# A change to a kernel

A Trainium2 kernel in raw Bass. Each change is traced through the code before it is run; then its result is given, and at the end why.

## The inputs

From the reference program:

~~~python
kernel_name = 'mk_decoder_preln_d1_seqx_r8_a07ee6'
~~~

The reference program's inputs, by name, type and shape:

~~~text
x: float32 [16, 128, 128]
ctx_1024: float32 [16, 128, 128]
fside_BxSxS2_0: float32 [16, 128, 128]
mask_BxS2_ik0: int32 [16, 128]
L0_attn_w_qkvb: float32 [3088, 128]
L0_attn_w_o: float32 [128, 1024]
L0_attn_ln_g: float32 [128]
L0_attn_ln_b: float32 [128]
L0_xattn_WQ_w: float32 [128, 128]
L0_xattn_WQ_b: float32 [128]
L0_xattn_WK_w: float32 [128, 128]
L0_xattn_WK_b: float32 [128]
L0_xattn_WV_w: float32 [128, 128]
L0_xattn_WV_b: float32 [128]
L0_xattn_WO_w: float32 [128, 128]
L0_xattn_WO_b: float32 [128]
L0_ffn_w_gate: float32 [512, 128]
L0_ffn_w_up: float32 [512, 128]
L0_ffn_w_down: float32 [128, 512]
~~~

## The kernel

This version passes the check below. Parts that the changes do not touch are left out, as marked.

~~~python
from contextlib import ExitStack
import concourse.bass as bass
import numpy as np
from concourse import mybir
ALU = mybir.AluOpType
ACT = mybir.ActivationFunctionType
AX_X = mybir.AxisListType.X
F32 = mybir.dt.float32
BF16 = mybir.dt.bfloat16
I32 = mybir.dt.int32
P = 128
T = 16
NB = 128
D = 128
H = 16
DH = 64
HC = 4
NC = H // HC
NP = HC // 2
# ... lines 20 to 25 left out
BT = B4 * T
KBW = B4 * 2 * T1
# ... lines 28 to 33 left out
FF = 512
LN_EPS = 1e-5
# ... lines 36 to 38 left out
ROUND = 12582912.0
def psum_uses():
    uses = [("xT", g) for g in range(4)] + [("beta",)]
    for c in range(NC + 1):
        if c < NC:
            uses += [("qk", c, n, p, a) for n in range(4) for p in range(NP) for a in range(2)]
        else:
            uses += [("xk", n) for n in range(4)]
        if c >= 1:
# ... lines 48 to 60 stand in the diff
def decoder_layer(nc, x, ctxT, fside, mask, maskT, wk, wq, wv, wbeta, wo, ln_g, ln_b,
                  xwq, xwk, xwv, xwo, xbq, xbk, xbv, xbo, wgate, wup, wdown, ident, sel, tri, out):
    USE = psum_uses()
    with ExitStack() as stack:
        def sb(name, shape, dt=F32):
            return stack.enter_context(nc.sbuf_tensor(name, shape, dt))
        def ps(name, shape):
            return stack.enter_context(nc.psum_tensor(name, shape, F32))
        def sem(name):
            return stack.enter_context(nc.semaphore(name))
        gram_dram = nc.dram_tensor("gram_scratch", (NC, 2, NB, T, RUN), F32, kind="Internal").ap()
        mem_dram = nc.dram_tensor("mem_scratch", (NC, NB, T, HC * T), F32, kind="Internal").ap()
        xs = sb("xs", [P, T, D])
        xn = sb("xn", [P, T, D])
# ... lines 75 to 82 left out
        xwq_s = sb("xwq_s", [P, D])
        xwk_s = sb("xwk_s", [P, D])
        xwv_s = sb("xwv_s", [P, D])
        xwo_s = sb("xwo_s", [P, D])
# ... lines 87 to 93 stand in the diff
        ones = sb("ones", [P, P])
        half = sb("half", [P, 4])
        stats = sb("stats", [P, T, 6])
        mv = sb("mv", [P, T, 2])
        rstd = sb("rstd", [P, T])
# ... lines 99 to 102 left out
        Kb = ra_[:, 0:8192].rearrange("p (t j k) -> p t j k", t=T, j=4)
        bias_s = ra_[:, 8192:10240].rearrange("p (t k) -> p t k", t=T)
        mrow = sb("mrow", [P, T, P])[:, :, :]
        ex = sb("ex", [P, 2, 512])
        rl = sb("rl", [P, 2, 512])
# ... lines 108 to 111 left out
        am = sb("am", [P, T, HC, T])
        tmp = sb("tmp", [P, 4 * 64])
        small = sb("small", [P, 8, T, HC])
        V = sb("V", [P, NG, HC * DH])
        mb = sb("mb", [P, NG, B8, HC * T])
        ot = sb("ot", [P, NP, T, NB])
        mb_flat = mb[:, :, :, :].rearrange("p a b c -> p (a b c)")
        QP = [ot[:, 0, :, :], ot[:, 1, :, :]] + [
            mb_flat[:, 2048 * k:2048 * k + 2048].rearrange("p (t q) -> p t q", t=T) for k in (1, 2)]
        pt = mb_flat[:, 0:2048].rearrange("p (j n) -> p j n", j=4)
        vp = V[:, :, :].rearrange("p a b -> p (a b)").rearrange("p (u h f) -> p u h f", u=2, h=H)
        tt = arena[:, 0:2 * H * P].rearrange("p (a h k) -> p a h k", a=2, h=H)
        pen = tt[:, 1, :, :]
        mx = sb("mx", [P, 2, H])
        rs = sb("rs", [P, 2, H])
        rden = sb("rden", [P, 2, H])
# ... lines 128 to 151 stand in the diff
        wqk_in = sem("wqk_in")
        w_in = sem("w_in")
        id_in = sem("id_in")
        c_in = sem("c_in")
        xw_in = sem("xw_in")
# ... lines 157 to 162 stand in the diff
        pool_step = sem("pool_step")
        ones_set = sem("ones_set")
        xn_ready = sem("xn_ready")
        var_ready = sem("var_ready")
        var_eps = sem("var_eps")
        rstd_ready = sem("rstd_ready")
# ... lines 169 to 179 left out
        apply_full = sem("apply_full")
# ... lines 181 to 185 left out
        s_full = sem("s_full")
        s_max = sem("s_max")
        t_exp = sem("t_exp")
        pt_full = sem("pt_full")
        pt_ev = [sem("pt_ev0"), sem("pt_ev1")]
        p_norm = sem("p_norm")
        rden_ready = sem("rden_ready")
# ... lines 193 to 207 stand in the diff
                    .rearrange("p q (b h s) -> p q b h s", b=B4, h=2)[:, :, :, e, :])
        def gram_copy(m, p, piece):
            q0, nq = PIECES[piece]
            g = 3 * (NP * m + p) + piece
            return (DG[:, m % 2, q0:q0 + nq, :, 2 * p:2 * p + 2, :].rearrange("p q b h s -> p (q b) (h s)"),
                    pg[:, g % 4, 0:nq * KBW].rearrange("p (r w) -> p r w", w=2 * T1))
        def drained(eng, use):
            eng.wait_ge(pj_free[USE[use] % 2], USE[use] // 2 + 1)
        def filled(eng, use):
            eng.wait_ge(pj_full, USE[use] + 1)
        block = stack.enter_context(nc.Block())
        @block.sync
        def _(sp):
            x_v = x.rearrange("t b d -> b t d")
            for g in range(4):
                sp.dma_start(xs[:, 4 * g:4 * g + 4, :], x_v[:, 4 * g:4 * g + 4, :]).then_inc(x_in[g], 16)
            sp.dma_start(id_s[:, :], ident).then_inc(id_in, 16)
# ... lines 225 to 230 stand in the diff
                         row_broadcast(tri, 2 * T * T)).then_inc(c_in, 16)
            for n, r in enumerate((ln_g, ln_b, xbv, xbo)):
                sp.dma_start(rows[:, n, :], row_broadcast(r, D)).then_inc(c_in, 16)
            sp.dma_start(cols[:, 0:1], xbq).then_inc(c_in, 16)
            sp.dma_start(cols[:, 1:2], xbk).then_inc(c_in, 16)
            sp.dma_start(sel_s[:, :], sel).then_inc(c_in, 16)
# ... lines 237 to 252 left out
            for c in range(NC):
# ... lines 254 to 272 left out
                if c == NC - 1:
                    filled(sp, ("qk", NC - 1, 3, NP - 1, 1))
                    sp.dma_start(ctx_s, ctxT).then_inc(ctx_in, 16)
                    sp.dma_start(bias_s, fside.rearrange("t q k -> q t k")).then_inc(bias_in, 16)
# ... lines 277 to 290 stand in the diff
        def _(pe):
            def take(use):
                n = USE[use]
                if n >= 2:
                    pe.wait_ge(pj_free[n % 2], n // 2)
                return bank(use)
# ... lines 297 to 356 left out
            def project_out(c):
                pe.wait_ge(apply_ev, 4 * NP * (c + 1))
                for g in range(4):
                    o = take(("wo", c, g))
                    for j in range(4):
                        for p in range(NP):
                            mm = nc.tensor.matmul(o[:, 128 * j:128 * j + 128], ot[:, p, 4 * g + j, :],
                                                  wo_s[:, NP * c + p, :], start=(p == 0), stop=(p == NP - 1))
                    mm.then_inc(pj_full, 1)
            for c in range(NC + 1):
                if c < NC:
                    units = [(n, p) for n in range(4) for p in range(NP)]
                    project_qk(c, *units[0])
                    for u, unit in enumerate(units):
# ... lines 371 to 376 stand in the diff
                    for n in range(4):
                        nc.tensor.matmul(take(("xk", n)), xwk_s[:, :], ctx_s[:, 512 * n:512 * n + 512],
                                         start=True, stop=True).then_inc(pj_full, 1)
# ... lines 380 to 383 left out
            for n in range(4):
# ... lines 385 to 389 left out
                mm.then_inc(pj_full, 1)
            for g in range(4):
                turn_rows("x1T", 1, g)
            for g in range(4):
                drained(pe, ("x1T", g))
                nc.tensor.matmul(take(("xq", g)), xwq_s[:, :], xT[:, 512 * g:512 * g + 512],
# ... lines 396 to 489 stand in the diff
                ins.then_inc(pj_free[USE[use] % 2], 1)
            for g in range(4):
                filled(act, ("xT", g))
                freed(nc.scalar.activation(
# ... lines 494 to 548 left out
            def place_queries(g):
                drained(act, ("xq", g))
                for j in range(2):
                    nc.scalar.activation(QP[j][:, 4 * g:4 * g + 4, :].rearrange("p t q -> p (t q)"), ex[:, g % 2, :],
# ... lines 553 to 626 stand in the diff
                v = xs[:, 4 * g:4 * g + 4, :]
                nc.gpsimd.tensor_tensor(v, v, rows[:, 1, :].unsqueeze(1).broadcast_to([P, 4, D]),
                                        ALU.add).then_inc(xs_biased, 1)
# ... lines 630 to 652 left out
            for ins in ((pen, mrow, mcol[:, :].unsqueeze(2).broadcast_to([P, T, P]), ALU.mult),
                        (bias_s, bias_s, pen, ALU.mult)):
                nc.gpsimd.tensor_tensor(ins[0], ins[1], ins[2], ins[3]).then_inc(pool_step, 1)
                steps += 1
                pool.wait_ge(pool_step, steps)
            nc.gpsimd.tensor_scalar(pen, pen, -1.0, -NEG, ALU.add, ALU.mult).then_inc(pool_step, 1)
            pool.wait_ge(pool_step, steps + 1)
# ... lines 660 to 668 stand in the diff
            for g in range(4):
                pool.wait_ge(xn_ready, 4 + g + 1)
# ... lines 671 to 684 stand in the diff
            norms = [0]
            def link(ins):
# ... lines 687 to 692 stand in the diff
                link(last)
                for t in range(4 * g, 4 * g + 4):
                    last = nc.vector.bn_aggr(mv[:, t, :], stats[:, t, :])
                last.then_inc(var_ready, 1)
                norms[0] += 1
                return norms[0]
            def normalise(dst, src, g, norm):
                dve.wait_ge(rstd_ready, norm)
                for t in range(4 * g, 4 * g + 4):
                    last = nc.vector.tensor_scalar(dst[:, t, :], src[:, t, :], mv[:, t, 0:1], rstd[:, t:t + 1],
                                                   ALU.subtract, ALU.mult)
                return last
            norm_of = []
            for g in range(5):
                if g < 4:
                    dve.wait_ge(x_in[g], 16)
                    norm_of.append(row_stats(xs, g))
# ... lines 710 to 716 stand in the diff
            link(nc.vector.tensor_scalar(beta[:, :, :], beta[:, :, :], 1.0, None, ALU.add))
            link(nc.vector.reciprocal(beta[:, :, :], beta[:, :, :]))
            def positive_features(c, n, p):
                u = NP * (4 * c + n) + p
# ... lines 721 to 744 left out
            def solve_start(c):
                dve.wait_ge(gh_in, 32 * (c + 1))
                if c >= 1:
                    dve.wait_ge(mt_sent, 16 * c)
                Hh, G = gh[:, 0, :, :, 0:T], gh[:, 1, :, :, 0:T]
                qsum, ksum = gh[:, 0, :, :, T], gh[:, 1, :, :, T]
                be = beta[:, :, HC * c:HC * c + HC]
                sht = "p s h t -> p t h s"
                def tri_of(k):
                    return tri_s[:, k, :, :].unsqueeze(2).broadcast_to(full)
                link(nc.vector.reciprocal(ra, ksum))
                link(nc.vector.tensor_tensor(am[:, :, :, :], tri_of(0), over_t(ra), ALU.mult))
                link(nc.vector.tensor_tensor(gm[:, :, :, :], G, am[:, :, :, :], ALU.mult))
                link(nc.vector.tensor_tensor(am[:, :, :, :], tri_of(1), over_t(ra), ALU.mult))
                link(nc.vector.tensor_tensor(yt[:, :, :, :].rearrange(sht), Hh, am[:, :, :, :], ALU.mult))
                nc.vector.tensor_reduce(kd, gm[:, :, :, :], AX_X, ALU.add)
                link(nc.vector.tensor_reduce(gam, yt[:, :, :, :].rearrange(sht), AX_X, ALU.add))
                if c >= 1:
                    add_projected(c - 1, 0)
                    add_projected(c - 1, 1)
                link(nc.vector.tensor_tensor(kd, kd, ra, ALU.mult))
                link(nc.vector.memset(kd[:, 0, :], 1.0))
                link(nc.vector.tensor_scalar(den, kd, MEM_EPS, None, ALU.add))
                nc.vector.reciprocal(u, den)
                link(nc.vector.scalar_tensor_tensor(out=gam, in0=qsum, scalar=MEM_EPS, in1=gam,
                                                    op0=ALU.mult, op1=ALU.add))
                link(nc.vector.reciprocal(gam, gam))
                nc.vector.tensor_scalar(gam, gam, MEM_SCALE, None, ALU.mult)
                link(nc.vector.tensor_tensor(r1, be, kd, ALU.mult))
                link(nc.vector.tensor_tensor(wm, r1, u, ALU.mult))
                link(nc.vector.tensor_tensor(rho, wm, u, ALU.mult))
                link(nc.vector.tensor_tensor(rho, rho, ra, ALU.mult))
                link(nc.vector.tensor_tensor(gm[:, :, :, :], gm[:, :, :, :],
                                             rho.unsqueeze(3).broadcast_to(full), ALU.mult))
# ... lines 779 to 791 left out
            def copy_values(c):
                for n in range(8):
                    use = ("v", c, n)
                    filled(dve, use)
                    nc.vector.tensor_copy(V[:, 2 * n:2 * n + 2, :].rearrange("p a b -> p (a b)"),
                                          bank(use)).then_inc(pj_free[USE[use] % 2], 1)
            def add_projected(c, g):
                use = ("wo", c, g)
# ... lines 800 to 820 stand in the diff
            solve_end(NC - 1)
            dve.wait_ge(bias_in, 32)
            nc.vector.tensor_scalar(mrow, mrow.bitcast(I32), 0.0, None, ALU.not_equal).then_inc(mask_ready, 1)
            copy_values(NC - 1)
            def attention_stats(g):
                drained(dve, ("wo", NC - 1, g))
# ... lines 827 to 870 left out
            for g in range(4):
# ... lines 872 to 881 left out
                for j in (2, 3):
                    last = nc.vector.tensor_scalar(
                        QP[j][:, 4 * g:4 * g + 4, :].rearrange("p t q -> p (t q)"), ex[:, g % 2, :],
                        sel_s[:, 4 + j:5 + j], None, ALU.mult)
                    last.then_inc(qp_ready[1], 1)
            dve.wait_ge(bias_ready, 1)
# ... lines 888 to 1000 stand in the diff
    a = {n: np.asarray(v) for n, v in inputs.items()}
    w = a["L0_attn_w_qkvb"].reshape(H, 3 * DH + 1, D)
# ... lines 1003 to 1039 left out
    for name, v in host.items():
        v = np.ascontiguousarray(v)
        arrays[f"in_{name}"] = v
        args.append(nc.dram_tensor(f"in_{name}", v.shape, mybir.dt.from_np(v.dtype), kind="ExternalInput").ap())
    args.append(nc.dram_tensor("out_0", (T, NB, D), F32, kind="ExternalOutput").ap())
# ... lines 1045 to 1047 left out
~~~

## The check

Each version is built for the chip and then run in the instruction-level simulator with its race detector on. The run must end, and the outputs must be finite and agree with the reference within bounds. A version can fail by a data race, a semaphore race, a deadlock, NaN or inf, wrong values, a read of memory that it has not written, or a refusal by the build. The simulator fills memory that was never written with NaN and refuses most reads of bytes that still belong to an earlier tile.

## Change 1, to the kernel above

~~~diff
--- before.py
+++ after.py
@@ -48,13 +48,6 @@
             uses += [("v", c - 1, n) for n in range(8)] + [("wo", c - 1, n) for n in range(4)]
     uses += [("xv", n) for n in range(4)]
     uses += [("x1T", g) for g in range(4)] + [("xq", g) for g in range(4)]
-    for i in range(T + 2):
-        if i >= 2:
-            uses.append(("xo", i - 2))
-        if 1 <= i <= T:
-            uses.append(("pv", i - 1))
-    uses += [("x2T", g) for g in range(4)]
-    uses += [("down", t) for t in range(T)]
     return {u: n for n, u in enumerate(uses)}
 def row_broadcast(dram, n):
     return bass.AP(tensor=dram.tensor, offset=0, ap=[[0, P], [1, n]])
@@ -87,7 +80,6 @@
         rows = sb("rows", [P, 4, D])
         cols = sb("cols", [P, 2])
         id_s = sb("id_s", [P, P])
-        id_b = sb("id_b", [P, P], BF16)
         sel_s = sb("sel_s", [P, 8])
         selb = sb("selb", [P, 4])
         tri_s = sb("tri_s", [P, 2, T, T])
@@ -128,24 +120,27 @@
         o2T = sb("o2T", [P, 2, D])
         mcol_i = sb("mcol_i", [P, T], I32)
         mcol = sb("mcol", [P, T])
-        wgu_f = mb_flat[:, 6144:6144 + 2 * FF].rearrange("p (a n) -> p a n", a=2)
-        wd_f = mb_flat[:, 7168:7168 + FF].rearrange("p (a n) -> p a n", a=4)
+        ot_flat = ot[:, :, :, :].rearrange("p a t b -> p (a t b)")
+        wgu_f = ot_flat[:, 0:2 * FF].rearrange("p (a n) -> p a n", a=2)
+        wd_f = ot_flat[:, 2 * FF:3 * FF].rearrange("p (a n) -> p a n", a=4)
         wgu_b = sb("wgu_b", [P, 2, FF], BF16)
         wd_b = sb("wd_b", [P, 4, D], BF16)
         wsum = sb("wsum", [P, 3])
         wmean = sb("wmean", [P, 3])
         wsc = sb("wsc", [P, 3])
-        fq = sb("fq", [P, 6, T])
-        xqb = sb("xqb", [P, 4, D], BF16)
-        xqT = ex[:, :, :].rearrange("p a n -> p (a n)").bitcast(BF16).rearrange("p (t k) -> p t k", t=T)
-        hs = tt[:, 0, :, :].rearrange("p h k -> p (h k)").rearrange("p (a n) -> p a n", n=FF)
-        gs = tt[:, 1, :, :].rearrange("p h k -> p (h k)").rearrange("p (a n) -> p a n", n=FF)
-        hq = rl[:, 0, :].bitcast(BF16).rearrange("p (a n) -> p a n", a=2)
-        hT = rl[:, 1, :].bitcast(BF16).rearrange("p (a n) -> p a n", a=2)
+        wgu2 = sb("wgu2", [P, 1])
+        fq = sb("fq", [P, 4, T])
         hqs = sb("hqs", [P, 2, 4])
+        th = ex
+        hh = rl
+        am_b = am[:, :, :, :].rearrange("p s h t -> p (s h t)").bitcast(BF16)
+        hT = am_b[:, 0:2 * FF].rearrange("p (a n) -> p a n", a=2)
+        xqT = am_b[:, 2 * FF:2 * FF + 2 * P].rearrange("p (a n) -> p a n", a=2)
         pj = ps("pj", [P, 2, 512])
         pg = ps("pg", [P, 4, 512])
         pa = ps("pa", [P, 2, 512])
+        p_pv = pj[:, 0, 0:D]
+        p_xo, p_xT, p_dn = (pj[:, 1, D * k:D * k + D] for k in range(3))
         def bank(use):
             return pj[:, USE[use] % 2, :]
         x_in = [sem(f"x_in{g}") for g in range(4)]
@@ -157,6 +152,7 @@
         ctx_in = sem("ctx_in")
         fw_in = sem("fw_in")
         bias_in = sem("bias_in")
+        wmean_full = sem("wmean_full")
         pj_full = sem("pj_full")
         pj_free = [sem("pj_free0"), sem("pj_free1")]
         dve_step = sem("dve_step")
@@ -193,15 +189,22 @@
         qp_ready = [sem("qp_ready0"), sem("qp_ready1")]
         vp_zero = sem("vp_zero")
         vp_ready = sem("vp_ready")
-        wq_ready = sem("wq_ready")
         wsum_ready = sem("wsum_ready")
-        fx_ready = sem("fx_ready")
+        o2T_ready = sem("o2T_ready")
+        pv_full = sem("pv_full")
+        xo_full = sem("xo_full")
+        xo_added = sem("xo_added")
+        xq_ready = sem("xq_ready")
+        xT_full = sem("xT_full")
+        xT_ready = sem("xT_ready")
         gu_full = sem("gu_full")
-        silu_ready = sem("silu_ready")
         gu_free = sem("gu_free")
+        tanh_ready = sem("tanh_ready")
         hq_ready = sem("hq_ready")
         hT_full = sem("hT_full")
         hT_ready = sem("hT_ready")
+        dn_full = sem("dn_full")
+        dn_added = sem("dn_added")
         out_sent = sem("out_sent")
         def keys_apart(e, slot, q):
             return (KQ[64 * e:64 * e + 64, slot, q, 2 * BT:KQW]
@@ -225,6 +228,9 @@
             sp.dma_start(wb_s[:, :], wbeta).then_inc(wqk_in, 16)
             sp.dma_start(wqk_s[:, :, 0, :], wq).then_inc(wqk_in, 16)
             sp.dma_start(wqk_s[:, :, 1, :], wk).then_inc(wqk_in, 16)
+            sp.dma_start(wgu_f[:, 0, :], wgate).then_inc(fw_in, 16)
+            sp.dma_start(wgu_f[:, 1, :], wup).then_inc(fw_in, 16)
+            sp.dma_start(wd_f[:, :, :], wdown).then_inc(fw_in, 16)
             sp.dma_start(wv_s[:, :], wv).then_inc(w_in, 16)
             sp.dma_start(wo_s[:, :, :], wo).then_inc(w_in, 16)
             sp.dma_start(tri_s[:, :, :, :].rearrange("p a t s -> p (a t s)"),
@@ -277,14 +283,9 @@
                     sp.dma_start(mrow.rearrange("p t k -> p (t k)").bitcast(I32),
                                  row_broadcast(mask, T * NB)).then_inc(bias_in, 16)
             send_matrices(NC - 1)
-            sp.wait_ge(apply_full, 4 * NP * NC)
-            sp.dma_start(wgu_f[:, 0, :], wgate).then_inc(fw_in, 16)
-            sp.dma_start(wgu_f[:, 1, :], wup).then_inc(fw_in, 16)
-            sp.dma_start(wd_f[:, :, :], wdown).then_inc(fw_in, 16)
             out_v = out.rearrange("t b d -> b t d")
             for g in range(4):
-                for t in range(4 * g, 4 * g + 4):
-                    drained(sp, ("down", t))
+                sp.wait_ge(dn_added, 4 * g + 4)
                 sp.dma_start(out_v[:, 4 * g:4 * g + 4, :], xs[:, 4 * g:4 * g + 4, :]).then_inc(out_sent, 16)
             sp.wait_ge(out_sent, 64)
         @block.tensor
@@ -371,6 +372,11 @@
                         if u + 1 < len(units):
                             project_qk(c, *units[u + 1])
                         grams(c, *unit)
+                    if c == 0:
+                        pe.wait_ge(wsum_ready, 1)
+                        pe.wait_ge(ones_set, 2)
+                        nc.tensor.matmul(pa[:, 0, 0:3], ones[:, :], wsum[:, :],
+                                         start=True, stop=True).then_inc(wmean_full, 1)
                 else:
                     pe.wait_ge(ctx_in, 16)
                     pe.wait_ge(xw_in, 64)
@@ -396,94 +402,87 @@
                                  start=True, stop=True).then_inc(pj_full, 1)
             for n in range(4):
                 drained(pe, ("xk", n))
-            for i in range(T + 2):
+            for g in range(4):
+                drained(pe, ("xq", g))
+            for i in range(T + 5):
+                t, tx, tg, td = i - 1, i - 2, i - 3, i - 4
+                here, before = i < T, 1 <= i <= T
                 def scores(j):
-                    if i >= 1:
-                        pe.wait_ge(t_exp, 4 * (i - 1) + j + 1)
-                    nc.tensor.matmul(pg[:, j, :], QP[j][:, i, :], Kb[:, i, :, :],
+                    n = 4 * i + j
+                    if n >= 2:
+                        pe.wait_ge(t_exp, n - 1)
+                    nc.tensor.matmul(pg[:, j % 2, :], QP[j][:, i, :], Kb[:, i, :, :],
                                      start=True, stop=True).then_inc(s_full, 1)
                 def turn_probs(j):
-                    n = 4 * (i - 1) + j
-                    pe.wait_ge(p_norm, n + 1)
-                    if n >= 2:
-                        pe.wait_ge(pt_ev[j % 2], n // 2)
+                    pe.wait_ge(p_norm, 4 * t + j + 1)
+                    if t >= 1 or j >= 2:
+                        pe.wait_ge(pt_ev[j % 2], 2 * t + j // 2)
                     for h in range(4):
                         mm = nc.tensor.transpose(pa[:, j % 2, 128 * h:128 * h + 128],
-                                                 tt[:, (i - 1) % 2, 4 * j + h, :], id_s[:, :])
+                                                 tt[:, t % 2, 4 * j + h, :], id_s[:, :])
                     mm.then_inc(pt_full, 1)
                 def weigh_values(j):
-                    t = i - 1
-                    o = take(("pv", t)) if j == 0 else bank(("pv", t))
-                    pe.wait_ge(pt_ev[j % 2], (4 * t + j) // 2 + 1)
+                    pe.wait_ge(pt_ev[j % 2], 2 * t + j // 2 + 1)
                     for h in range(4 * j, 4 * j + 4):
-                        mm = nc.tensor.matmul(o[:, 0:128], vp[:, t % 2, h, :], pt[:, j, 128 * (h % 4):128 * (h % 4) + 128],
+                        mm = nc.tensor.matmul(p_pv, vp[:, t % 2, h, :], pt[:, j, 128 * (h % 4):128 * (h % 4) + 128],
                                               start=(h == 0), stop=(h == H - 1))
                     return mm
-                here, before = i < T, 1 <= i <= T
                 if here:
                     if i % 4 == 0:
                         for e in range(2):
                             pe.wait_ge(qp_ready[e], 2 * (i // 4 + 1))
                     scores(0)
                     scores(1)
-                if i >= 2:
-                    t = i - 2
-                    o = take(("xo", t))
-                    drained(pe, ("pv", t))
-                    nc.tensor.matmul(o[:, 0:128], o2T[:, t % 2, :], xwo_s[:, :],
-                                     start=True, stop=True).then_inc(pj_full, 1)
+                if 0 <= tx < T:
+                    pe.wait_ge(o2T_ready, tx + 1)
+                    if tx >= 1:
+                        pe.wait_ge(xo_added, tx)
+                    nc.tensor.matmul(p_xo, o2T[:, tx % 2, :], xwo_s[:, :], start=True, stop=True).then_inc(xo_full, 1)
+                if 0 <= tg < T:
+                    pe.wait_ge(xq_ready, tg + 1)
+                    if tg >= 1:
+                        pe.wait_ge(xT_ready, tg)
+                    nc.tensor.transpose(p_xT, xn[:, tg, :], id_s[:, :]).then_inc(xT_full, 1)
                 if before:
                     turn_probs(0)
                     turn_probs(1)
+                if 0 <= tg < T:
+                    pe.wait_ge(xT_ready, tg + 1)
+                    if tg >= 1:
+                        pe.wait_ge(gu_free, tg)
+                    for k in range(2):
+                        mm = nc.tensor.matmul(pg[:, 2 + k, :], xqT[:, tg % 2, :], wgu_b[:, k, :],
+                                              start=True, stop=True)
+                    mm.then_inc(gu_full, 1)
                 if here:
                     scores(2)
                     scores(3)
                 if before:
-                    pe.wait_ge(vp_ready, i)
+                    if t >= 1:
+                        pe.wait_ge(o2T_ready, t)
+                    pe.wait_ge(vp_ready, t + 1)
                     weigh_values(0)
                     turn_probs(2)
                     weigh_values(1)
                     turn_probs(3)
                     weigh_values(2)
-                    weigh_values(3).then_inc(pj_full, 1)
-            pe.wait_ge(wsum_ready, 1)
-            pe.wait_ge(ones_set, 2)
-            nc.tensor.matmul(pg[:, 3, 0:3], ones[:, :], wsum[:, :], start=True, stop=True).then_inc(s_full, 1)
-            pe.wait_ge(wq_ready, 1)
-            for g in range(4):
-                pe.wait_ge(fx_ready, g + 1)
-                o = take(("x2T", g))[:, 0:256].bitcast(BF16)
-                for j in range(4):
-                    mm = nc.tensor.transpose(o[:, 128 * j:128 * j + 128], xqb[:, j, :], id_b[:, :])
-                mm.then_inc(pj_full, 1)
-            for i in range(T + 2):
-                if i < T:
-                    if i % 4 == 0:
-                        drained(pe, ("x2T", i // 4))
-                    if i >= 2:
-                        pe.wait_ge(gu_free, i - 1)
-                    for k in range(2):
-                        mm = nc.tensor.matmul(pg[:, 2 * (i % 2) + k, :], xqT[:, i, :], wgu_b[:, k, :],
-                                              start=True, stop=True)
-                    mm.then_inc(gu_full, 1)
-                if 1 <= i <= T:
-                    t = i - 1
-                    pe.wait_ge(hq_ready, t + 1)
-                    if t >= 2:
-                        pe.wait_ge(hT_ready, t - 1)
-                    o = pa[:, t % 2, 0:256].bitcast(BF16)
+                if 0 <= td < T:
+                    pe.wait_ge(hq_ready, td + 1)
+                    pe.wait_ge(pt_ev[0], 2 * min(t + 1, T))
                     for k in range(4):
-                        mm = nc.tensor.transpose(o[:, 128 * k:128 * k + 128],
-                                                 hq[:, t % 2, 128 * k:128 * k + 128], id_b[:, :])
+                        mm = nc.tensor.transpose(pa[:, 0, 128 * k:128 * k + 128],
+                                                 hh[:, td % 2, 128 * k:128 * k + 128], id_s[:, :])
                     mm.then_inc(hT_full, 1)
-                if i >= 2:
-                    t = i - 2
-                    pe.wait_ge(hT_ready, t + 1)
-                    o = take(("down", t))
+                if before:
+                    weigh_values(3).then_inc(pv_full, 1)
+                if 0 <= td < T:
+                    pe.wait_ge(hT_ready, td + 1)
+                    if td >= 1:
+                        pe.wait_ge(dn_added, td)
                     for k in range(4):
-                        mm = nc.tensor.matmul(o[:, 0:128], hT[:, t % 2, 128 * k:128 * k + 128], wd_b[:, k, :],
+                        mm = nc.tensor.matmul(p_dn, hT[:, td % 2, 128 * k:128 * k + 128], wd_b[:, k, :],
                                               start=(k == 0), stop=(k == 3))
-                    mm.then_inc(pj_full, 1)
+                    mm.then_inc(dn_full, 1)
         @block.scalar
         def _(act):
             def freed(ins, use):
@@ -553,74 +552,71 @@
                                          ACT.Copy, scale=sel_s[:, 4 + j:5 + j]).then_inc(qp_ready[0], 1)
             for g in range(4):
                 place_queries(g)
-            for i in range(T + 2):
+            for i in range(T + 5):
+                t, tg, td = i - 1, i - 3, i - 4
+                here, before = i < T, 1 <= i <= T
                 def exps(j):
                     act.wait_ge(s_max, 4 * i + j + 1)
                     if i >= 2:
                         act.wait_ge(pt_full, 4 * (i - 2) + j + 1)
                     for h in range(4 * j, 4 * j + 4):
                         last = nc.scalar.activation(
-                            tt[:, i % 2, h, :], pg[:, j, 128 * (h % 4):128 * (h % 4) + 128], ACT.Exp,
+                            tt[:, i % 2, h, :], pg[:, j % 2, 128 * (h % 4):128 * (h % 4) + 128], ACT.Exp,
                             bias=mx[:, i % 2, h:h + 1], scale=-1.0, accum_out=rs[:, i % 2, h:h + 1])
                     last.then_inc(t_exp, 1)
                 def copy_probs(j):
-                    t = i - 1
                     act.wait_ge(pt_full, 4 * t + j + 1)
                     if t >= 1:
-                        filled(act, ("pv", t - 1))
+                        act.wait_ge(pv_full, t)
                     nc.scalar.activation(pt[:, j, :], pa[:, 0, :], ACT.Copy).then_inc(pt_ev[0], 1)
-                here, before = i < T, 1 <= i <= T
+                if 0 <= tg < T:
+                    act.wait_ge(xT_full, tg + 1)
+                    if tg >= 2:
+                        act.wait_ge(gu_full, tg - 1)
+                    nc.scalar.activation(xqT[:, tg % 2, :], p_xT, ACT.Copy, bias=-ROUND).then_inc(xT_ready, 1)
                 if here:
                     exps(0)
-                    exps(1)
                 if before:
                     copy_probs(0)
+                if here:
+                    exps(1)
+                if 0 <= tg < T:
+                    act.wait_ge(gu_full, tg + 1)
+                    if tg >= 2:
+                        act.wait_ge(gu_free, tg - 1)
+                    nc.scalar.activation(th[:, tg % 2, :], pg[:, 2, :], ACT.Tanh,
+                                         scale=fq[:, 2, tg:tg + 1]).then_inc(tanh_ready, 1)
                 if here:
                     exps(2)
                 if before:
                     copy_probs(2)
                 if here:
                     exps(3)
+                if 0 <= td < T:
+                    act.wait_ge(hT_full, td + 1)
+                    if td >= 2:
+                        act.wait_ge(dn_full, td - 1)
+                    nc.scalar.activation(hT[:, td % 2, :], pa[:, 0, :], ACT.Copy, bias=-ROUND).then_inc(hT_ready, 1)
                 if before:
-                    t = i - 1
-                    filled(act, ("pv", t))
+                    act.wait_ge(pv_full, t + 1)
                     if t >= 2:
-                        filled(act, ("xo", t - 2))
-                    freed(nc.scalar.activation(o2T[:, t % 2, :], bank(("pv", t))[:, 0:128], ACT.Copy), ("pv", t))
-            for g in range(4):
-                filled(act, ("x2T", g))
-                freed(nc.scalar.activation(xqT[:, 4 * g:4 * g + 4, :].rearrange("p t k -> p (t k)"),
-                                           bank(("x2T", g))[:, 0:256].bitcast(BF16), ACT.Copy), ("x2T", g))
-            for i in range(T + 1):
-                if i < T:
-                    act.wait_ge(gu_full, i + 1)
-                    if i >= 2:
-                        act.wait_ge(gu_free, i - 1)
-                    nc.scalar.activation(gs[:, i % 2, :], pg[:, 2 * (i % 2), :], ACT.Silu,
-                                         scale=fq[:, 2, i:i + 1]).then_inc(silu_ready, 1)
-                if i >= 1:
-                    t = i - 1
-                    act.wait_ge(hT_full, t + 1)
-                    if t >= 2:
-                        filled(act, ("down", t - 2))
-                    nc.scalar.activation(hT[:, t % 2, :], pa[:, t % 2, 0:256].bitcast(BF16),
-                                         ACT.Copy).then_inc(hT_ready, 1)
+                        act.wait_ge(xo_full, t - 1)
+                    nc.scalar.activation(o2T[:, t % 2, :], p_pv, ACT.Copy).then_inc(o2T_ready, 1)
         @block.gpsimd
         def _(pool):
             norms = [0]
-            def inverse_std(groups):
-                for g in groups:
-                    norms[0] += 1
-                    pool.wait_ge(var_ready, norms[0])
-                    r = rstd[:, 4 * g:4 * g + 4]
-                    nc.gpsimd.tensor_scalar(r, mv[:, 4 * g:4 * g + 4, 1], LN_EPS, 1.0,
-                                            ALU.add, ALU.mult).then_inc(var_eps, 1)
-                    pool.wait_ge(var_eps, norms[0])
-                    nc.gpsimd.tensor_tensor(r, r, half[:, :], ALU.pow).then_inc(rstd_ready, 1)
+            def inverse_std(t0, n):
+                norms[0] += 1
+                pool.wait_ge(var_ready, norms[0])
+                r = rstd[:, t0:t0 + n]
+                nc.gpsimd.tensor_scalar(r, mv[:, t0:t0 + n, 1], LN_EPS, 1.0, ALU.add, ALU.mult).then_inc(var_eps, 1)
+                pool.wait_ge(var_eps, norms[0])
+                nc.gpsimd.tensor_tensor(r, r, half[:, 0:n], ALU.pow).then_inc(rstd_ready, 1)
             nc.gpsimd.memset(ones[:, :], 1.0).then_inc(ones_set, 1)
             nc.gpsimd.memset(half[:, :], -0.5).then_inc(ones_set, 1)
             pool.wait_ge(ones_set, 2)
-            inverse_std(range(4))
+            for g in range(4):
+                inverse_std(4 * g, 4)
             pool.wait_ge(c_in, 144)
             for g in range(4):
                 pool.wait_ge(xn_ready, g + 1)
@@ -660,9 +656,9 @@
             nc.gpsimd.tensor_tensor(bias_s, bias_s, pen, ALU.add).then_inc(bias_ready, 1)
             for g in range(5):
                 if g < 4:
-                    inverse_std([g])
+                    inverse_std(4 * g, 4)
                 if g >= 1:
-                    inverse_std([g - 1])
+                    inverse_std(4 * g - 4, 4)
                 if g == 0:
                     pool.wait_ge(apply_full, 4 * NP * NC)
                     nc.gpsimd.memset(vp, 0.0).then_inc(vp_zero, 1)
@@ -671,14 +667,16 @@
                 v = xs[:, 4 * g:4 * g + 4, :]
                 nc.gpsimd.tensor_tensor(v, v, rows[:, 3, :].unsqueeze(1).broadcast_to([P, 4, D]),
                                         ALU.add).then_inc(xs_biased, 1)
-            for t in range(T):
+            for t in range(T + 3):
                 for j in range(4):
-                    pool.wait_ge(rden_ready, 4 * t + j + 1)
-                    v = tt[:, t % 2, 4 * j:4 * j + 4, :]
-                    nc.gpsimd.tensor_tensor(
-                        v, v, rden[:, t % 2, 4 * j:4 * j + 4].unsqueeze(2).broadcast_to([P, 4, P]),
-                        ALU.mult).then_inc(p_norm, 1)
-            inverse_std(range(4))
+                    if t < T:
+                        pool.wait_ge(rden_ready, 4 * t + j + 1)
+                        v = tt[:, t % 2, 4 * j:4 * j + 4, :]
+                        nc.gpsimd.tensor_tensor(
+                            v, v, rden[:, t % 2, 4 * j:4 * j + 4].unsqueeze(2).broadcast_to([P, 4, P]),
+                            ALU.mult).then_inc(p_norm, 1)
+                    if j == 0 and 2 <= t < T + 2:
+                        inverse_std(t - 2, 1)
         @block.vector
         def _(dve):
             count = [0]
@@ -687,6 +685,12 @@
                 count[0] += 1
                 ins.then_inc(dve_step, 1)
                 dve.wait_ge(dve_step, count[0])
+            def mark(ins):
+                count[0] += 1
+                ins.then_inc(dve_step, 1)
+                return count[0]
+            def after(n):
+                dve.wait_ge(dve_step, n)
             def row_stats(src, g):
                 for t in range(4 * g, 4 * g + 4):
                     last = nc.vector.bn_stats(stats[:, t, :], src[:, t, :])
@@ -710,7 +714,6 @@
                 if g >= 1:
                     normalise(xn, xs, g - 1, norm_of[g - 1]).then_inc(xn_ready, 1)
             dve.wait_ge(c_in, 144)
-            link(nc.vector.tensor_copy(id_b[:, :], id_s[:, :]))
             link(nc.vector.tensor_scalar(mcol[:, :], mcol_i[:, :], 0.0, None, ALU.not_equal))
             nc.vector.tensor_scalar(selb[:, :], sel_s[:, 0:4], cols[:, 1:2], None, ALU.mult).then_inc(selb_ready, 1)
             drained(dve, ("beta",))
@@ -800,21 +803,47 @@
                 filled(dve, use)
                 v = xn[:, 4 * g:4 * g + 4, :].rearrange("p t d -> p (t d)")
                 nc.vector.tensor_tensor(v, bank(use), v, ALU.add).then_inc(pj_free[USE[use] % 2], 1)
+            weights = ((wgu_f[:, 0, :], wgu_b[:, 0, :]), (wgu_f[:, 1, :], wgu_b[:, 1, :]),
+                       (wd_f[:, :, :].rearrange("p a b -> p (a b)"), wd_b[:, :, :].rearrange("p a b -> p (a b)")))
+            def sum_weights():
+                dve.wait_ge(fw_in, 48)
+                for k, (w, _b) in enumerate(weights):
+                    last = nc.vector.tensor_reduce(wsum[:, k:k + 1], w, AX_X, ALU.add, apply_absolute_value=True)
+                last.then_inc(wsum_ready, 1)
+            def quantise_weights():
+                dve.wait_ge(wmean_full, 1)
+                link(nc.vector.tensor_scalar(wmean[:, :], pa[:, 0, 0:3], 1.0 / (FF * D), 1e-5, ALU.mult, ALU.max))
+                nc.vector.tensor_scalar(wgu2[:, :], wmean[:, 0:1], wmean[:, 1:2], 0.5, ALU.mult, ALU.mult)
+                link(nc.vector.reciprocal(wsc[:, :], wmean[:, :]))
+                for k, (w, _b) in enumerate(weights):
+                    last = nc.vector.tensor_scalar(w, w, wsc[:, k:k + 1], 1.0, ALU.mult, ALU.min)
+                link(last)
+                for w, _b in weights:
+                    last = nc.vector.tensor_scalar(w, w, -1.0, ROUND, ALU.max, ALU.add)
+                link(last)
+                for w, b in weights:
+                    last = nc.vector.tensor_scalar(b, w, ROUND, None, ALU.subtract)
+                link(last)
             for c in range(NC):
                 units = [(n, p) for n in range(4) for p in range(NP)]
                 positive_features(c, *units[0])
+                if c == 0:
+                    sum_weights()
                 for k, unit in enumerate(units):
                     if k + 1 < len(units):
                         positive_features(c, *units[k + 1])
                     copy_grams(c, *unit)
+                    if c == 1 and k == 0:
+                        solve_start(0)
                     if c >= 1 and 1 <= k <= 5:
                         solve_columns(T - 1 - 3 * (k - 1), T - 3 - 3 * (k - 1))
                     if c >= 1 and k == 5:
                         solve_end(c - 1)
-                if c >= 1:
+                if c == 0:
+                    quantise_weights()
+                else:
                     copy_values(c - 1)
-                solve_start(c)
-                if c >= 1:
+                    solve_start(c)
                     add_projected(c - 1, 2)
                     add_projected(c - 1, 3)
             solve_columns(T - 1, 1)
@@ -888,113 +917,115 @@
             dve.wait_ge(vp_zero, 1)
             drained(dve, ("xv", 3))
             dve.wait_ge(xs_biased, 8)
-            for i in range(T + 2):
+            for i in range(T + 6):
+                t, tx, tg, td = i - 1, i - 2, i - 3, i - 5
+                here, before, row, gate = i < T, 1 <= i <= T, 0 <= tx < T, 0 <= tg < T
                 def largest(j):
                     dve.wait_ge(s_full, 4 * i + j + 1)
                     for h in range(4):
-                        hh = 4 * j + h
-                        s = pg[:, j, 128 * h:128 * h + 128]
-                        last = nc.vector.tensor_tensor_reduce(s, s, bias_s[:, i, :], -1.0, 3.0e38,
-                                                              ALU.add, ALU.min, mx[:, i % 2, hh:hh + 1])
+                        s = pg[:, j % 2, 128 * h:128 * h + 128]
+                        last = nc.vector.tensor_tensor_reduce(s, s, bias_s[:, i, :], -1.0, 3.0e38, ALU.add, ALU.min,
+                                                              mx[:, i % 2, 4 * j + h:4 * j + h + 1])
                     last.then_inc(s_max, 1)
                 def invert_sums(j):
                     dve.wait_ge(t_exp, 4 * i + j + 1)
                     r = slice(4 * j, 4 * j + 4)
                     nc.vector.reciprocal(rden[:, i % 2, r], rs[:, i % 2, r]).then_inc(rden_ready, 1)
                 def copy_probs(j):
-                    t = i - 1
                     dve.wait_ge(pt_full, 4 * t + j + 1)
                     if t >= 1:
-                        filled(dve, ("pv", t - 1))
+                        dve.wait_ge(pv_full, t)
                     nc.vector.tensor_copy(pt[:, j, :], pa[:, 1, :]).then_inc(pt_ev[1], 1)
-                here, before = i < T, 1 <= i <= T
-                if here:
-                    for j in range(3):
-                        largest(j)
-                    invert_sums(0)
-                    largest(3)
-                    invert_sums(1)
+                if 0 <= td < T:
+                    dve.wait_ge(dn_full, td + 1)
+                    nc.vector.scalar_tensor_tensor(out=xs[:, td, :], in0=p_dn, scalar=hqs[:, td % 2, 3:4],
+                                                   in1=xs[:, td, :], op0=ALU.mult, op1=ALU.add).then_inc(dn_added, 1)
+                if here:
+                    largest(0)
+                    largest(1)
                 if before:
                     copy_probs(1)
+                if row:
+                    dve.wait_ge(xo_full, tx + 1)
+                    nc.vector.tensor_tensor(xs[:, tx, :], p_xo, xs[:, tx, :], ALU.add).then_inc(xo_added, 1)
+                    dve.wait_ge(xo_added, tx + 1)
+                    k = mark(nc.vector.bn_stats(stats[:, tx, :], xs[:, tx, :]))
+                if here:
+                    invert_sums(0)
+                if row:
+                    after(k)
+                    nc.vector.bn_aggr(mv[:, tx, :], stats[:, tx, :]).then_inc(var_ready, 1)
+                    norms[0] += 1
+                if here:
+                    largest(2)
+                    invert_sums(1)
+                if row:
+                    y = xn[:, tx, :]
+                    a127, inv, fg, fgu = (fq[:, k, tx:tx + 1] for k in range(4))
+                    dve.wait_ge(rstd_ready, norms[0])
+                    kx = mark(nc.vector.tensor_scalar(y, xs[:, tx, :], mv[:, tx, 0:1], rstd[:, tx:tx + 1],
+                                                      ALU.subtract, ALU.mult))
+                if here:
+                    largest(3)
+                if gate:
+                    h = hh[:, tg % 2, :]
+                    raw, amax, scale, down = (hqs[:, tg % 2, k:k + 1] for k in range(4))
+                    dve.wait_ge(tanh_ready, tg + 1)
+                    if tg >= 2:
+                        dve.wait_ge(hT_full, tg - 1)
+                    kh = mark(nc.vector.scalar_tensor_tensor(out=h, in0=th[:, tg % 2, :], scalar=1.0,
+                                                             in1=pg[:, 2, :], op0=ALU.add, op1=ALU.mult))
+                if row:
+                    after(kx)
+                    kx = mark(nc.vector.tensor_reduce(a127, y, AX_X, ALU.max, apply_absolute_value=True))
+                if gate:
+                    after(kh)
+                    nc.vector.tensor_tensor(h, h, pg[:, 3, :], ALU.mult).then_inc(gu_free, 1)
+                if row:
+                    after(kx)
+                    kx = mark(nc.vector.tensor_scalar(a127, a127, 1e-5, 1.0 / 127.0, ALU.max, ALU.mult))
                 if here:
                     invert_sums(2)
+                if gate:
+                    dve.wait_ge(gu_free, tg + 1)
+                    kh = mark(nc.vector.tensor_reduce(raw, h, AX_X, ALU.max, apply_absolute_value=True))
+                if row:
+                    after(kx)
+                    kx = mark(nc.vector.reciprocal(inv, a127))
+                if gate:
+                    after(kh)
+                    kh = mark(nc.vector.tensor_scalar(amax, raw, fq[:, 3, tg:tg + 1], 1e-5, ALU.mult, ALU.max))
+                if row:
+                    nc.vector.tensor_scalar(fg, a127, wmean[:, 0:1], 0.5, ALU.mult, ALU.mult)
+                    nc.vector.tensor_scalar(fgu, a127, a127, wgu2[:, :], ALU.mult, ALU.mult)
+                    after(kx)
+                    kx = mark(nc.vector.tensor_scalar(y, y, inv, 127.0, ALU.mult, ALU.min))
+                if gate:
+                    after(kh)
+                    kh = mark(nc.vector.reciprocal(scale, amax))
+                    nc.vector.tensor_scalar(down, amax, wmean[:, 2:3], 1.0 / 127.0, ALU.mult, ALU.mult)
                 if before:
                     copy_probs(3)
+                if gate:
+                    after(kh)
+                    kh = mark(nc.vector.tensor_scalar(scale, scale, fq[:, 3, tg:tg + 1], 127.0, ALU.mult, ALU.mult))
+                if row:
+                    after(kx)
+                    nc.vector.tensor_scalar(y, y, -128.0, ROUND, ALU.max, ALU.add).then_inc(xq_ready, 1)
+                if gate:
+                    after(kh)
+                    kh = mark(nc.vector.tensor_scalar(h, h, scale, 127.0, ALU.mult, ALU.min))
                 if here:
                     invert_sums(3)
                     if i >= 2:
-                        filled(dve, ("pv", i - 2))
+                        dve.wait_ge(pv_full, i - 1)
                     v = vp[:, i % 2, 0, 0:DK]
                     nc.vector.tensor_copy(
                         bass.AP(tensor=v.tensor, offset=v.offset, ap=[v.ap[0], [D + DK, H], [1, DK]]),
                         vx[:, i, :].rearrange("p (h e) -> p h e", e=DK)).then_inc(vp_ready, 1)
-                if i >= 2:
-                    t = i - 2
-                    use = ("xo", t)
-                    filled(dve, use)
-                    nc.vector.tensor_tensor(xs[:, t, :], bank(use)[:, 0:128], xs[:, t, :],
-                                            ALU.add).then_inc(pj_free[USE[use] % 2], 1)
-            for t in (T - 2, T - 1):
-                drained(dve, ("xo", t))
-            dve.wait_ge(fw_in, 48)
-            weights = ((wgu_f[:, 0, :], wgu_b[:, 0, :]), (wgu_f[:, 1, :], wgu_b[:, 1, :]),
-                       (wd_f[:, :, :].rearrange("p a b -> p (a b)"), wd_b[:, :, :].rearrange("p a b -> p (a b)")))
-            for k, (w, _b) in enumerate(weights):
-                last = nc.vector.tensor_reduce(wsum[:, k:k + 1], w, AX_X, ALU.add, apply_absolute_value=True)
-            last.then_inc(wsum_ready, 1)
-            dve.wait_ge(s_full, 4 * T + 1)
-            link(nc.vector.tensor_scalar(wmean[:, :], pg[:, 3, 0:3], 1.0 / (FF * D), 1e-5, ALU.mult, ALU.max))
-            link(nc.vector.reciprocal(wsc[:, :], wmean[:, :]))
-            for k, (w, _b) in enumerate(weights):
-                last = nc.vector.tensor_scalar(w, w, wsc[:, k:k + 1], 1.0, ALU.mult, ALU.min)
-            link(last)
-            for w, _b in weights:
-                last = nc.vector.tensor_scalar(w, w, -1.0, ROUND, ALU.max, ALU.add)
-            link(last)
-            for w, b in weights:
-                last = nc.vector.tensor_scalar(b, w, ROUND, None, ALU.subtract)
-            last.then_inc(wq_ready, 1)
-            for g in range(4):
-                link(normalise(xn, xs, g, row_stats(xs, g)))
-                r = slice(4 * g, 4 * g + 4)
-                y = xn[:, r, :]
-                link(nc.vector.tensor_reduce(fq[:, 0, r], y, AX_X, ALU.max, apply_absolute_value=True))
-                link(nc.vector.tensor_scalar(fq[:, 0, r], fq[:, 0, r], 1e-5, 1.0 / 127.0, ALU.max, ALU.mult))
-                link(nc.vector.reciprocal(fq[:, 1, r], fq[:, 0, r]))
-                nc.vector.tensor_scalar(fq[:, 2, r], fq[:, 0, r], wmean[:, 0:1], None, ALU.mult)
-                nc.vector.tensor_scalar(fq[:, 3, r], fq[:, 0, r], wmean[:, 1:2], None, ALU.mult)
-                for t in range(4 * g, 4 * g + 4):
-                    last = nc.vector.tensor_scalar(xn[:, t, :], xn[:, t, :], fq[:, 1, t:t + 1], 127.0,
-                                                   ALU.mult, ALU.min)
-                link(last)
-                link(nc.vector.tensor_scalar(y, y, -128.0, ROUND, ALU.max, ALU.add))
-                if g >= 1:
-                    filled(dve, ("x2T", g - 1))
-                nc.vector.tensor_scalar(xqb[:, :, :], y, ROUND, None, ALU.subtract).then_inc(fx_ready, 1)
-            for i in range(T + 2):
-                if i < T:
-                    h = hs[:, i % 2, :]
-                    s = hqs[:, i % 2, :]
-                    dve.wait_ge(silu_ready, i + 1)
-                    nc.vector.scalar_tensor_tensor(out=h, in0=pg[:, 2 * (i % 2) + 1, :], scalar=fq[:, 3, i:i + 1],
-                                                   in1=gs[:, i % 2, :], op0=ALU.mult, op1=ALU.mult).then_inc(gu_free, 1)
-                    dve.wait_ge(gu_free, i + 1)
-                    link(nc.vector.tensor_reduce(s[:, 0:1], h, AX_X, ALU.max, apply_absolute_value=True))
-                    link(nc.vector.tensor_scalar(s[:, 0:1], s[:, 0:1], 1e-5, 1.0 / 127.0, ALU.max, ALU.mult))
-                    link(nc.vector.reciprocal(s[:, 1:2], s[:, 0:1]))
-                    nc.vector.tensor_scalar(s[:, 2:3], s[:, 0:1], wmean[:, 2:3], None, ALU.mult)
-                    link(nc.vector.tensor_scalar(h, h, s[:, 1:2], 127.0, ALU.mult, ALU.min))
-                    link(nc.vector.tensor_scalar(h, h, -128.0, ROUND, ALU.max, ALU.add))
-                    if i >= 2:
-                        dve.wait_ge(hT_full, i - 1)
-                    nc.vector.tensor_scalar(hq[:, i % 2, :], h, ROUND, None, ALU.subtract).then_inc(hq_ready, 1)
-                if i >= 1 and i - 1 < T:
-                    t = i - 1
-                    use = ("down", t)
-                    filled(dve, use)
-                    nc.vector.scalar_tensor_tensor(out=xs[:, t, :], in0=bank(use)[:, 0:128],
-                                                   scalar=hqs[:, t % 2, 2:3], in1=xs[:, t, :],
-                                                   op0=ALU.mult, op1=ALU.add).then_inc(pj_free[USE[use] % 2], 1)
+                if gate:
+                    after(kh)
+                    nc.vector.tensor_scalar(h, h, -128.0, ROUND, ALU.max, ALU.add).then_inc(hq_ready, 1)
 def kernel(**inputs):
     import concourse.bacc as bacc
     from concourse.bass_utils import run_bass_kernel_spmd
~~~

### Trace

1. The diff, hunk by hunk.
 - `psum_uses` loses pv, xo, x2T and down.
 - `id_b` is dropped.
 - `wgu_f`/`wd_f` move from `mb_flat` to `ot_flat[0:1536]`. `th`=`ex`, `hh`=`rl`, and `hT`/`xqT` lie in `am`. `p_pv` is in pj bank 0; `p_xo`, `p_xT`, `p_dn` are in pj bank 1.
 - The semaphores change, and SP loads the FFN weights early.
 - PE gets the wmean matmul into `pa[:, 0, 0:3]` at c == 0, and one loop of T+5 trips joins attention and FFN.
 - ACT follows, with Tanh for Silu. Pool's `inverse_std(t0, n)` is interleaved.
 - DVE gets `mark`/`after`, early weight quantisation, a moved `solve_start(0)` and a loop of T+6 trips.

2. Weights in `ot`: can apply output overwrite them? `ot` holds 2·16·128 = 4096 floats and 1536 are used. DVE waits `fw_in, 48` (three DMAs of 16). `quantise_weights` ends in `link(last)` at the end of c == 0. Apply of chunk 0 needs the matrices that `solve_end(0)` yields, later on DVE at c == 1. The unseen apply code is taken to consume them, as `send_matrices` implies. Closed.

3. wmean: PE waits `wsum_ready, 1` after all c == 0 units. DVE issues `sum_weights` after its first features, so no cycle arises. DVE then waits `wmean_full, 1` after its last copy_grams. The next printed use of `pa` is attention, and apply is behind `solve_end(0)`. Closed.

4. `solve_start(0)` moved to c == 1, k == 0. `solve_columns(15, 13)` runs at k == 1, after it, and `solve_end(0)` at k == 5. `solve_start(1)` still follows `copy_values(0)` and holds `add_projected(0, 0)` and `(0, 1)`. Every call occurs once, in the old relative order.

5. Views: `am` is 16·4·16 = 1024 floats = 2048 bf16; `hT` takes 1024 and `xqT` 256. `am` is last written by DVE's solve, and ACT first writes there after `xT_full`, which hangs on DVE's `xq_ready`. `ex` is read by DVE's QP copies before its attention loop, and `tanh` comes after the same chain. Closed.

6. Arithmetic. silu(g) = 0.5·g·(1 + tanh(g/2)). `fg` = a127·wmean0·0.5 is the tanh scale. `h` = (th+1)·pg2·pg3, and `fgu` = a127²·wmean0·wmean1·0.5. `amax` = max(raw·fgu, 1e-5); h is scaled by fgu·127/amax; `down` = amax·wmean2/127. This equals the old formula. The values 12582912+q are exact in fp32, the transpose into fp32 PSUM keeps them, and Copy with `bias=-ROUND` gives q, an integer that bf16 holds. The Trainium skill's ScalarE page defines ACTIVATE as `func(scale * in + bias)`. Each VectorE operation has at most one PSUM tensor input.

7. DVE read-after-write. The Trainium skill's Vector engine page says the DRAIN does not make a same-engine read safe.
 - Row chain: bn_stats → `after(k)` → bn_aggr; normalise → reduce → scale → reciprocal → clamp → ROUND, each behind `after(kx)`.
 - `fg` and `fgu` carry no increment, but the later marked clamp is waited for before `xq_ready`.
 - Gate chain: `after(kh)` or `gu_free` stands before each use. `down` is covered by the marked scale operation after it.
 - A mark with another outstanding has one engine incrementing in FIFO order, so the counts are unambiguous.

8. Slots, trip i = 6 (t=5, tx=4, tg=3; PE/ACT td=2, DVE td=1).
 - scores n=24 waits `t_exp, 23`: exp of n=22 in the same bank is finished.
 - xo waits `xo_added, 4`. xT waits `xT_ready, 3`. Gate waits `gu_free, 3`.
 - hh transposes wait `pt_ev[0], 12`: both even copies of t=5 are done. The next `turn_probs(0)` follows PE's `hT_ready, 3`, so `pa[:, 0]` is free.
 - `hh` slot 1: `hT_full, 2` means tile 1 has been transposed. `th`, `hT`, `xqT` and `o2T` have matching slot waits.

9. Deadlock on that trip?
 - PE's xT needs `xq_ready, 4`, from DVE trip 5. Gate needs ACT's xT copy, first in ACT's trip.
 - scores(3) needs exps(1), which needs copy_probs(0), whose transposes precede.
 - DVE's `rstd_ready` needs Pool: it does norm j=0 of t=6 (fed by `invert_sums(0)`, earlier in the DVE trip), then `inverse_std(4, 1)`.
 - PE's hh needs `hq_ready, 3` (DVE trip 5). dn needs `dn_added, 2`, from the top of DVE trip 6, which needs `dn_full, 2`, from PE trip 5. No cycle.
 - Ends: dn for td=15 is at PE trip 19, DVE consumes it at trip 20 (T+6 = 22), and SP waits at most `dn_added, 16`. Pool's `range(T + 3)` covers `inverse_std(15, 1)` at 17. Norm counters on both sides start attention at the same value and add 16.

10. Accumulation bits. The Trainium skill's PSUM page says a first matmul clears bits over the whole bank. In bank 1 only dn accumulates, in four consecutive matmuls. pv has bank 0 to itself: between `weigh_values` calls PE writes only `pa`. Closed.

11. Bank 1 shared by three users: can PE write one slice while another engine reads a second?
 - xT against DVE's xo read: for i ≤ 16, DVE does `copy_probs(1)` first, and its `pt_full` follows xT in PE's order. These are ordered.
 - At i = 17 `before` is false, so xT(14) and the read of `p_xo` are unordered.
 - DVE's `p_dn` read at the top of trip i and PE's xo in trip i: xo waits `o2T_ready, i-1` and `xo_added, i-2`, neither of which follows that read. Earlier trips put two fp32 score matmuls between; from i = 16 nothing does.
 - ACT's `p_xT` read and DVE's `p_xo` read are also unordered.
 The bytes are disjoint (128 columns each), so no value is lost by address. By the PSUM page, chip engines in one bank and quadrant may collide. Whether the race detector reports disjoint bytes in one bank is not fixed by the printed lines. This stays open.

12. Correction to step 9: PE's dn also needs `hT_ready`, after ACT's exps(3). That needs `largest(3)`, which waits on `s_full` from scores(3), earlier on PE. Still no cycle.

13. Weighing. Byte-level ordering, counts, slots and arithmetic all close. The one exposure is step 11, a bank conflict near the tail, possible rather than certain under the check. The riskiest byte-level access is the hh transpose into `pa[:, 0]`, closed by `pe.wait_ge(pt_ev[0], 2 * min(t + 1, T))`. The forecast is a pass, with the bank conflict as the main alternative.

Verdict before the run: it passes the check (chance of passing: 60 in 100).

### Result

The version failed with a data race.

~~~text
PsumBankConflict: PSUM bank conflict (core 0): DVE READ(pj) and the earlier Activation READ(pj) both use PSUM bank 1, partitions 0-31, and nothing orders them: the earlier instruction is Activation instruction #296 and engine DVE is only synchronized with Activation instructions through #295.
Prior Instruction I-3360 : ACT Activation wait:S[xT_full]>=1 out=[dt.bfloat16@am_set+1024:[[2048, 128], [1, 128]]] in=[dt.float32@pj_set+640:[[1024, 128], [1, 128]], -12582912, 1, 0] func=ActivationFunctionType.Copy  update:S[xT_ready]++1
Current Instruction I-5576 : DVE TensorTensor wait:S[xo_full]>=2 out=[dt.float32@xs_set+128:[[2048, 128], [1, 128]]] in=[dt.float32@pj_set+512:[[1024, 128], [1, 128]], dt.float32@xs_set+128:[[2048, 128], [1, 128]]] op=AluOpType.add  update:S[xo_added]++1
~~~

## Trying a fix

Step 11's last bullet: Activation's `p_xT` read, `I-3360`, and DVE's `p_xo` read, `I-5576`, share bank 1. `p_xT` belongs in bank 0, whose only reader is Activation; step 11's tail gaps between `p_xo` and `p_dn` need waits on `dn_added` and `xo_added`.

~~~diff
--- before.py
+++ after.py
@@ -141,5 +141,6 @@
         pa = ps("pa", [P, 2, 512])
         p_pv = pj[:, 0, 0:D]
-        p_xo, p_xT, p_dn = (pj[:, 1, D * k:D * k + D] for k in range(3))
+        p_xT = pj[:, 0, D:2 * D]
+        p_xo, p_dn = (pj[:, 1, D * k:D * k + D] for k in range(2))
         def bank(use):
             return pj[:, USE[use] % 2, :]
@@ -436,4 +437,6 @@
                 if 0 <= tx < T:
                     pe.wait_ge(o2T_ready, tx + 1)
+                    if i >= 5:
+                        pe.wait_ge(dn_added, i - 4)
                     if tx >= 1:
                         pe.wait_ge(xo_added, tx)
@@ -478,4 +481,5 @@
                 if 0 <= td < T:
                     pe.wait_ge(hT_ready, td + 1)
+                    pe.wait_ge(xo_added, min(tx + 1, T))
                     if td >= 1:
                         pe.wait_ge(dn_added, td)
~~~

In bank 0, PE's xT follows `o2T_ready` and the next `weigh_values` follows `xT_ready`. In bank 1, each write now follows DVE's last read of either slice. The new waits look back to DVE's trip top or its xo add, both fed by earlier PE work, so no cycle appears. The remaining risk is a hidden fault later in the joined loop, or the numerical bounds; a pass is more likely. Chance of passing: 83 in 100.

The patched version passed the check.

The run confirms the patch under the check; the patched version was not run on a chip. It cures the fault: the two reads no longer share a bank. No run tested the two waits alone. "Tail gaps" is false for the `dn_added` pair, open from i = 5; only the `xo_added` pair is a tail gap, and it opens at i = 17: through i = 16, `weigh_values(3)` waits for DVE's `copy_probs(3)`, which follows the xo read. Step 11 does not list that pair. A DVE wait on `xT_ready` before its xo add could also order the two reads, but it would leave DVE's `p_dn` read unordered with `p_xT`.

## Why change 1 failed

The PSUM page and the message decide it: two engines in one bank and quadrant conflict, reads against reads and disjoint columns included. Before the change, `take` reserved a whole pj bank for each use and waited on `pj_free` before reusing it.

A chip would be harmed whenever the reads overlap: ScalarE-read with VectorE-read was measured to raise `PSUM_COLLISION`, mostly with wrong data.

The trace in hindsight. Step 11 wrote the failing pair, then left it open whether the check would report disjoint columns in one bank.

Step 13's "near the tail, possible rather than certain" is false: the first trip with both reads, i = 3, already lacks the order.

Step 11 also credited the two score matmuls with separating DVE's `p_dn` read from PE's xo. Time between is no order: `t_exp` does not follow that read, so this pair is open from i = 5, not from i = 16. The patched version closes it with `dn_added`, and removes the i = 17 pair by moving `p_xT` to bank 0.

Step 13's "The one exposure is step 11" is false too. Step 11 omits DVE's `p_dn` read against PE's xT and against Activation's `p_xT` read, both open from i = 5, and PE's dn write against DVE's `p_xo` read at i = 17. The move of `p_xT` removes the first two, and the `xo_added` wait orders the third.

To carry over. When results for different engines are packed into one PSUM bank, list every pair of accesses by two different engines to one bank and quadrant, reads against reads included, and require that semaphores order them, directly or through other instructions, even where the columns are disjoint.
